# A change to a kernel

A Trainium2 kernel in raw Bass. Each change is traced through the code before it is run; then its result is given, and at the end why.

## The inputs

The reference program's inputs, by name, type and shape:

~~~text
L0_attn_hidden_states: float32 [8, 512, 512]
L0_attn_w_q: float32 [512, 512]
L0_attn_w_kv: float32 [64, 512]
L0_attn_w_proj: float32 [512, 512]
L0_attn_b_proj: float32 [512]
L0_ffn_gate_w: float32 [32, 512]
L0_ffn_gate_bias: float32 [32]
L0_ffn_fc1_w: float32 [256, 512]
L0_ffn_fc2_w: float32 [512, 256]
L0_ffn_w1: float32 [32, 256, 256]
L0_ffn_w2: float32 [32, 256, 256]
L0_ffn_shared_up_w: float32 [1024, 512]
L0_ffn_shared_down_w: float32 [512, 1024]
~~~

## The kernel

This version passes the check below. Parts that the changes do not touch are left out, as marked.

~~~python
import numpy as np
import concourse.bass as bass
from concourse import mybir
from contextlib import ExitStack
F32 = mybir.dt.float32
F32R = mybir.dt.float32r
U32 = mybir.dt.uint32
I32 = mybir.dt.int32
ALU = mybir.AluOpType
ACT = mybir.ActivationFunctionType
AX = mybir.AxisListType
P = 128
B, S, D = 8, 512, 512
T = B * S
TB = S // P
G = T // P
KC = D // P
NH, HD = 16, 32
LAT, INTER, E = 256, 256, 32
# ... lines 20 to 25 left out
FG = LAT + E
FULL_TILES = T * TOPK // P
SLOT_TILES = FULL_TILES + E
SLOTS = SLOT_TILES * P
ROW = LAT + E + 1
SPARE = P
BIG = 3.0e38
BASE = 16
# ... lines 34 to 38 left out
NCONST = _at
def at(i, per, n):
    return i * per + (BASE + n)
def three(pe, out, lhs, rhs, first, last):
    (lh, ll), (rh, rl) = lhs, rhs
    pe.matmul(out, ll, rh, start=first, stop=False)
    pe.matmul(out, lh, rl, start=False, stop=False)
    return pe.matmul(out, lh, rh, start=False, stop=last)
# ... lines 47 to 59 left out
def front(nc, x, consts, fc1g, xnt_hi, xnt_lo, xlat, cst, logits):
    with ExitStack() as ctx:
        def sb(name, shape, dt=F32):
            return ctx.enter_context(nc.sbuf_tensor(name, shape, dt))
        def sem(name):
            return ctx.enter_context(nc.semaphore(name))
        R = 2
        ident = cst[:, COL["ident"]]
# ... lines 68 to 81 left out
        pt = [ctx.enter_context(nc.psum_tensor(f"f_pt{c}", [P, S], F32)) for c in range(KC)]
        pf = [ctx.enter_context(nc.psum_tensor(f"f_pf{i}", [P, S], F32)) for i in range(TB)]
# ... lines 84 to 101 left out
        def first(i):
# ... lines 103 to 122 left out
        def _(act):
# ... lines 124 to 142 left out
            def latent(i, u):
# ... lines 144 to 146 left out
                for t in range(TB):
                    act.wait_ge(fc_done, after(i, u, TB, t + 1))
                    nc.scalar.activation(xl[u % R][:, t, :], pf[t][:, 0:FG], ACT.Copy).then_inc(xl_made, 1)
# ... lines 150 to 155 left out
        def _(pe):
            pe.sem_inc(xnt_done, BASE)
            pe.sem_inc(fc_done, BASE)
            pe.wait_ge(ident_in, 16)
            def turn(i, u):
                pe.wait_ge(lo_made, after(i, u, KC, 0))
                for t in range(TB):
                    pe.wait_ge(xn_made, after(i, u, TB, t + 1))
                    for c in range(KC):
                        mm = pe.transpose(pt[c][:, t * P:(t + 1) * P], xn[:, t, c * P:(c + 1) * P], ident)
                    mm.then_inc(xnt_done, 1)
            def multiply(i, u):
# ... lines 168 to 170 left out
                for t in range(TB):
                    pe.wait_ge(xl_made, after(i, u - 1, TB, t + 1))
                    for c in range(KC):
                        tok = slice(t * P, (t + 1) * P)
                        mm = three(pe, pf[t][:, 0:FG], (hi[u % R][:, c, tok], lo[u % R][:, c, tok]),
                                   (whi[:, c, :], wlo[:, c, :]), c == 0, c == KC - 1)
                    mm.then_inc(fc_done, 1)
            pipeline(pe, ((1, turn), (2, multiply)), B // R, R)
        @block.vector
        def _(dve):
            for s_ in (veps_made, xn_made, lo_made, lg_made, chain):
                dve.sem_inc(s_, BASE)
            NC = 3 * TB
            def statistics(i, u):
# ... lines 185 to 189 left out
                dve.sem_inc(passed, 1)
# ... lines 191 to 194 left out
            def normalise(i, u):
# ... lines 196 to 206 left out
                for t in range(TB):
                    dve.wait_ge(xnt_done, after(i, u, TB, t + 1 - TB))
                    nc.vector.tensor_scalar(xn[:, t, :], xt[u][:, t, :], mv[:, t, 0:1], rstd[:, t:t + 1],
                                            ALU.subtract, ALU.mult).then_inc(xn_made, 1)
            def low(i, u):
                dve.wait_ge(fc_done, after(i, u - R, TB, TB))
                if not first(i):
                    dve.wait_ge(xnt_saved[u % R], stored(i, u - R))
                for c in range(KC):
                    dve.wait_ge(hi_made, after(i, u, KC, c + 1))
                    nc.vector.tensor_tensor(lo[u % R][:, c, :], pt[c][:, :], hi[u % R][:, c, :].bitcast(F32),
                                            ALU.subtract).then_inc(lo_made, 1)
            def copy_logits(i, u):
                for t in range(TB):
                    dve.wait_ge(xl_made, after(i, u, TB, t + 1))
                    nc.vector.tensor_copy(logits[:, bass.ds(i * R * TB + (u * TB + t), 1), :],
                                          xl[u % R][:, t:t + 1, LAT:FG]).then_inc(lg_made, 1)
# ... lines 224 to 230 stand in the diff
        def sem(name):
            return ctx.enter_context(nc.semaphore(name))
        R, W = 4, 2048
        pieces = []
        for dram, hi, lo in halves:
# ... lines 236 to 240 left out
        score = sb("r_score", [P, G, E])
# ... lines 242 to 253 left out
        before = [sb(f"r_before{i}", [P, G, E]) for i in range(2)]
# ... lines 255 to 263 left out
        pt = [ctx.enter_context(nc.psum_tensor(f"r_pt{c}", [P, S], F32)) for c in range(4)]
        landed = [sem(f"r_landed{r}") for r in range(R)]
        hi_made, lo_made, proj_in = sem("r_hi_made"), sem("r_lo_made"), sem("r_proj_in")
        chain, b_in, exp_made, picked_made = sem("r_dve_chain"), sem("r_b_in"), sem("r_exp_made"), sem("r_picked_made")
# ... lines 268 to 272 left out
        def _(sp):
            sp.dma_start(bia[:, :], bias.partition_broadcast(P)).then_inc(b_in, 16)
            for to, src in ((xh, xnt_hi), (xlo, xnt_lo)):
                sp.dma_start(to[:, :, :].bitcast(F32), src[0]).then_inc(x_in, 16)
# ... lines 277 to 280 left out
            sp.dma_start(proj_in_sb, wproj).then_inc(proj_in, 16)
            for halves_of in (xnt_hi, xnt_lo):
                sp.dma_start(halves_of[B], halves_of[0]).then_inc(copied, 16)
            sp.wait_ge(expert_made, 1)
            sp.dma_start(experts_dram.rearrange("(p q) -> p q", p=P), expert_i[:, :]).then_inc(expert_saved, 16)
# ... lines 286 to 290 left out
        def _(pool):
            nc.gpsimd.memset(empty[:, :], 0.0).then_inc(empty_made, 1)
            pool.wait_ge(empty_made, 1)
            nc.gpsimd.tensor_copy(empty[:, ROW - 1:ROW].bitcast(U32), cst[:, COL["spare"]]).then_inc(empty_made, 1)
            pool.wait_ge(empty_made, 2)
            pool.dma_start(xs[FULL_TILES * P:SLOTS, :].rearrange("(a p) r -> p a r", p=P),
                           empty[:, :].unsqueeze(1).broadcast_to([P, E, ROW])).then_inc(tail_sent, 16)
            for k, (dram, hi, lo, n) in enumerate(pieces):
                pool.wait_ge(hi_made, k + 1)
                nc.gpsimd.tensor_tensor(lo, stage[:, k % R, 0:n], hi.bitcast(F32), ALU.subtract).then_inc(lo_made, 1)
# ... lines 301 to 307 stand in the diff
        @block.tensor
        def _(pe):
            pe.wait_ge(picked_made, 1)
            pe.wait_ge(ones_made, 1)
            for h in range(2):
                half_g = slice(h * G // 2, (h + 1) * G // 2)
                pe.matmul(pt[h][:, :], cst[:, COL["tri"]], picked[:, half_g, :], start=True, stop=True)
                pe.matmul(pt[2 + h][:, :], ones[:, :], picked[:, half_g, :], start=True, stop=True).then_inc(counted, 1)
        @block.vector
        def _(dve):
# ... lines 318 to 327 left out
            dve.wait_ge(exp_made, 1)
            dve.wait_ge(b_in, 16)
            link(nc.vector.tensor_scalar(score[:, :, :], score[:, :, :], 1.0, None, ALU.add))
            link(nc.vector.reciprocal(score[:, :, :], score[:, :, :]))
            link(nc.vector.tensor_tensor(biased[:, :, :], score[:, :, :],
# ... lines 333 to 358 left out
            for g in range(G):
                last = nc.vector.max(top8[:, g, :], biased[:, g, :])
            link(last)
            for g in range(G):
                last = nc.vector.match_replace(out=other[:, g, :], in_to_replace=top8[:, g, :],
# ... lines 364 to 366 left out
            dve.sem_inc(picked_made, 1)
# ... lines 368 to 402 left out
            for h in range(2):
                gs = slice(h * G // 2, (h + 1) * G // 2)
                link(nc.vector.tensor_tensor(other[:, gs, :], other[:, gs, :],
                                             pt[h][:, :].rearrange("p (g e) -> p g e", e=E), ALU.add))
            link(nc.vector.scalar_tensor_tensor(out=other[:, :, :], in0=other[:, :, :], scalar=1.0, in1=picked[:, :, :],
                                                op0=ALU.add, op1=ALU.mult))
            for g in range(G):
                last = nc.vector.max(top8[:, g, :], other[:, g, :])
            link(last)
            link(nc.vector.tensor_scalar(slots_sb[:, :, :], top8[:, :, :], -1.0, None, ALU.add))
            link(nc.vector.tensor_tensor(pad[0][:, :], start[:, :], count[:, :], ALU.add))
            link(nc.vector.tensor_scalar(pad[0][:, :], pad[0][:, :], cst[:, COL["lane"]], None, ALU.add))
# ... lines 415 to 418 left out
            link(nc.vector.tensor_copy(pads_sb[:, :], pad[0][:, :]))
            link(nc.vector.tensor_tensor(owner[:, :, :], end[:, :].unsqueeze(1).broadcast_to([P, 3, E]),
                                         cst[:, COL["tile"]].unsqueeze(2).broadcast_to([P, 3, E]), ALU.is_le))
            link(nc.vector.tensor_reduce(expert_f[:, :], owner[:, :, :], AX.X, ALU.add))
            link(nc.vector.tensor_scalar(expert_f[:, :], expert_f[:, :], float(E - 1), None, ALU.min))
            nc.vector.tensor_copy(expert_i[:, :], expert_f[:, :]).then_inc(expert_made, 1)
NSLOT = NH + 1
HC = NH // KC
SHALF = S // 2
# ... lines 428 to 434 stand in the diff
U_ORDER = []
for _s in range(NH):
    U_ORDER.append(f"up{_s}")
    if _s in Q_AT:
        U_ORDER.append(f"q{Q_AT[_s]}")
U_ORDER += ["q0", "kv", "vt"]
QK_AT = {"q1": 0, "q2": 1, "q3": 2, "q0": 3, "kv": 4}
NQK = len(QK_AT)
NU = len(U_ORDER)
U_AT = {n: k for k, n in enumerate(U_ORDER)}
def middle(nc, x, bproj, xnt_hi, xnt_lo, xh, xlo, xlat, wq, wkv, wproj, wup, wdown, cst, weights_sb, slots_sb, pads_sb, empty, xs, sums, partial):
    with ExitStack() as ctx:
        def sb(name, shape, dt=F32):
            return ctx.enter_context(nc.sbuf_tensor(name, shape, dt))
        def sem(name):
            return ctx.enter_context(nc.semaphore(name))
        def pb(name):
            return ctx.enter_context(nc.psum_tensor(name, [P, S], F32))
        ident = cst[:, COL["ident"]]
        mask = cst[:, COL["mask"]]
        tables = {"q": (cst[:, COL["cosq"]], cst[:, COL["sinq"]]), "k": (cst[:, COL["cosk"]], cst[:, COL["sink"]])}
# ... lines 456 to 458 left out
        kv = sb("m_kv", [P, S])
        q = sb("m_q", [P, S])
        rot = sb("m_rot", [P, S])
        qhi = sb("m_qhi", [P, S], F32R)
# ... lines 463 to 474 stand in the diff
        sqhi = sb("m_sqhi", [P, 2, SHALF], F32R)
        sqlo = sb("m_sqlo", [P, 2, SHALF], F32R)
        res = sb("m_res", [P, TB, D])
        bp = sb("m_bp", [P, D])
# ... lines 479 to 481 left out
        psT = [pb(f"m_psT{i}") for i in range(2)]
        psO, psU = pb("m_psO"), pb("m_psU")
        psY = [pb(f"m_psY{i}") for i in range(2)]
        dve_passed, pool_passed, sp_passed = sem("m_dve_passed"), sem("m_pool_passed"), sem("m_sp_passed")
        u_done, s_done, t_done, pv_done = sem("m_u_done"), sem("m_s_done"), sem("m_t_done"), sem("m_pv_done")
# ... lines 487 to 495 stand in the diff
        qs_in = [[sem(f"m_qs_in{u}_{j}") for j in range(HC)] for u in range(2)]
        saved = sem("m_saved")
        row_in = [sem(f"m_row_in{u}") for u in range(2)]
        idx_made = [sem(f"m_idx_made{u}") for u in range(2)]
# ... lines 500 to 504 left out
        def stacked(b, c):
            return b * (2 * NQ) + (16 * BASE + NQ * (c // 2 + c % 2))
# ... lines 507 to 509 left out
        def _(sp):
            def load_tokens(b, h):
                tok = slice(h * SHALF, (h + 1) * SHALF)
                for to, src, landed in ((xh, xnt_hi, xh_in), (xlo, xnt_lo, xlo_in)):
                    sp.dma_start(to[:, :, tok].bitcast(F32),
                                 src[bass.ds(b, 1)].rearrange("a p c s -> (a p) c s")[:, :, tok]).then_inc(landed, 16)
            def stack(b, c, turn):
                sp.wait_ge(hi_made, at(turn, NQK, QK_AT[f"q{c}"] + 1))
                sp.sem_inc(sp_passed, 1)
                sp.wait_ge(s_done, at(b, NH * TB, HC * TB * (c - 1)))
                def move(j, k, src):
                    sp.dma_start(qs[k * HD:(k + 1) * HD, c % 2, j, :].bitcast(F32),
                                 src[j * HD:(j + 1) * HD, :].bitcast(F32)).then_inc(qs_in[c % 2][j], 16)
                for j in range(HC):
# ... lines 524 to 528 left out
            for j in range(HC):
                sp.sem_inc(qs_in[0][j], 16 * BASE - NQ)
                sp.sem_inc(qs_in[1][j], 16 * BASE)
            sp.dma_start(bp[:, :], bproj.partition_broadcast(P)).then_inc(bp_in, 16)
            stack(0, 0, -1)
            with sp.Fori(0, B) as b:
                stack(b, 1, b)
                sp.wait_ge(saved, b * 16 + 16 * BASE)
# ... lines 537 to 539 left out
                sp.wait_ge(u_done, at(b, NU, U_AT["q3"] + 1))
                load_tokens(b + 1, 0)
                stack(b, 3, b)
                sp.wait_ge(u_done, at(b, NU, U_AT["up15"] + 1))
# ... lines 544 to 548 left out
        def _(pool):
            for e in range(E):
                pool.indirect_dma_start(out=xs, out_offset=bass.IndirectOffsetOnAxis(ap=pads_sb[:, e:e + 1], axis=0),
                                        in_=empty[:, :], in_offset=None, bounds_check=SLOTS - 1,
                                        oob_is_err=False).then_inc(pads_sent, 16)
            pool.wait_ge(pads_sent, 16 * E)
            for a in sums:
                pool.dma_start(a[T:T + SPARE, :], empty[:, 0:LAT]).then_inc(zeroed, 16)
            with pool.Fori(0, G // 2) as i:
                for a in sums:
                    pool.dma_start(a[bass.ds(i * 2 * P, 2 * P), :].rearrange("(g p) l -> p g l", p=P),
                                   empty[:, 0:LAT].unsqueeze(1).broadcast_to([P, 2, LAT])).then_inc(zeroed, 16)
                for u in range(2):
                    pool.dma_start(row[u][:, 0:LAT], xlat[bass.ds(i * 2 * P + u * P, P), :]).then_inc(row_in[u], 16)
                    nc.gpsimd.tensor_copy(row[u][:, LAT:LAT + E].unsqueeze(1),
                                          weights_sb[:, bass.ds(i * 2 + u, 1), :]).then_inc(idx_made[u], 1)
                    nc.gpsimd.tensor_copy(row[u][:, ROW - 1:ROW].bitcast(U32),
                                          cst[:, bass.ds(i * 2 + (COL["token"].start + u), 1)]).then_inc(idx_made[u], 1)
                    nc.gpsimd.tensor_copy(idx[u][:, :].unsqueeze(1),
                                          slots_sb[:, bass.ds(i * 2 + u, 1), :]).then_inc(idx_made[u], 1)
                for u in range(2):
                    pool.wait_ge(row_in[u], i * 16 + 16)
                    pool.wait_ge(idx_made[u], i * 3 + 3)
                    pool.sem_inc(pool_passed, 1)
                    for k in range(TOPK):
                        pool.indirect_dma_start(out=xs, out_offset=bass.IndirectOffsetOnAxis(ap=idx[u][:, k:k + 1], axis=0),
                                                in_=row[u][:, :], in_offset=None).then_inc(sent[u], 16)
                for u in range(2):
                    pool.wait_ge(sent[u], i * (16 * TOPK) + 16 * TOPK)
# ... lines 578 to 587 stand in the diff
                if name == "kv":
                    act.wait_ge(v_made, at(b, 1, 0))
                    act.wait_ge(lo_made, at(b, NQK, QK_AT["kv"] + 1 - NQK))
                else:
                    act.wait_ge(lo_made, at(b, NQK, QK_AT[name] if name in ("q2", "q3") else 0 if name == "q1" else QK_AT["q3"] + 1))
                nc.scalar.activation((kv if name == "kv" else q)[:, :], psU[:, :], ACT.Copy).then_inc(qk_copied, 1)
            def high(b, name):
                act.wait_ge(rotated, at(b, NQK, QK_AT[name] + 1))
                if name == "kv":
                    act.wait_ge(s_done, at(b, NH * TB, NH * TB))
                    nc.scalar.activation(ks[:, :], kv[0:96, :], ACT.Copy).then_inc(hi_made, 1)
                else:
                    c = int(name[1:])
                    bb, cc = before(b if c else b + 1, c)
# ... lines 602 to 611 stand in the diff
                    act.wait_ge(s_out, at(b, NH * TB, k + 1))
                    if i == ROWS[0]:
                        act.wait_ge(inv_made, at(b, NH, h - 1))
# ... lines 615 to 630 stand in the diff
                    act.wait_ge(sqhi_made, at(b, NH, s))
                    nc.scalar.activation(relu[:, :], psU[:, 0:SHALF], ACT.Relu).then_inc(relu_made, 1)
                    act.wait_ge(relu_made, at(b, NH, s + 1))
                    act.wait_ge(y_step, at(b, NH, s - 1))
                    nc.scalar.activation(sqhi[:, s % 2, :], relu[:, :], ACT.Square).then_inc(sqhi_made, 1)
                for s in range(NSLOT):
                    t = s - 1
                    if s < NH:
# ... lines 639 to 654 stand in the diff
                        copy_out(b, "q0")
                    if t >= 0 and t % HC == HC - 1:
                        act.wait_ge(pv_done, at(b, NH, t + 1))
                        act.wait_ge(y_done, at(b, 4, 0))
                        nc.scalar.activation(ot[:, t // HC, :], psO[:, :], ACT.Copy).then_inc(o_out, 1)
# ... lines 660 to 665 stand in the diff
            act.wait_ge(saved, 16 * (BASE + B))
        @block.vector
        def _(dve):
            dve.sem_inc(rot_step, BASE - 2 * 3)
# ... lines 670 to 679 stand in the diff
                r_ = rot[0:96, :] if name == "kv" else rot[:, :]
                cos, sin = (a[0:96, :] if name == "kv" else a for a in tables["k" if name == "kv" else "q"])
                if 0 in parts:
                    dve.wait_ge(qk_copied, at(b, NQK, n + 1))
                    dve.wait_ge(rotated, at(b, NQK, n))
                    dve.sem_inc(dve_passed, 1)
                    nc.vector.stream_shuffle(r_, x_, [(i + HD // 2) % HD for i in range(HD)]).then_inc(rot_step, 1)
# ... lines 687 to 692 left out
            def low_part(b, name):
                dve.wait_ge(hi_made, at(b, NQK, QK_AT[name] + 1))
                dve.wait_ge(rotated, at(b, NQK, QK_AT[name] + 1))
                if name == "kv":
                    nc.vector.tensor_tensor(ks[HD:2 * HD, :], kv[HD:2 * HD, :], ks[HD:2 * HD, :].bitcast(F32),
                                            ALU.subtract).then_inc(lo_made, 1)
                else:
                    c = int(name[1:])
                    bb, cc = before(b if c else b + 1, c)
                    for j in range(HC):
# ... lines 703 to 713 stand in the diff
                low_part(-1, name)
            place_values(-1)
            with dve.Fori(0, B) as b:
                def mask_and_min(h, i):
                    k = h * TB + ROWS.index(i)
                    dve.wait_ge(s_done, at(b, NH * TB, k + 1))
                    if i == ROWS[0]:
                        dve.wait_ge(t_done, at(b, 3 * NH, 3 * (h - 1)))
                        dve.wait_ge(exp_done, at(b, NH * TB, TB * (h - 1)))
                        dve.wait_ge(scaled, at(b, NH, h - 1))
                    n = (i + 1) * P
                    dve.sem_inc(dve_passed, 1)
                    nc.vector.tensor_tensor_reduce(out=sc[:, h % 2, SPC[i]:SPC[i] + n], in0=psS[k % 2][:, 0:n],
                                                   in1=mask[:, S - n:S], scale=1.0, scalar=3.0e38, op0=ALU.add,
                                                   op1=ALU.min, accum_out=low[:, h % 2, i:i + 1]).then_inc(s_out, 1)
                def scale(h):
                    dve.wait_ge(exp_done, at(b, NH * TB, TB * (h + 1)))
                    nc.vector.reciprocal(inv[:, h % 2, :], total[:, h % 2, :]).then_inc(inv_made, 1)
                    dve.wait_ge(inv_made, at(b, NH, h + 1))
                    for i in range(TB):
                        cols = sc[:, h % 2, SPC[i]:SPC[i] + (i + 1) * P]
                        last = nc.vector.tensor_scalar(cols, cols, inv[:, h % 2, i:i + 1], None, ALU.mult)
                    last.then_inc(scaled, 1)
                def shared(s):
                    dve.wait_ge(relu_made, at(b, NH, s + 1))
                    dve.wait_ge(sqlo_made, at(b, NH, s))
                    nc.vector.tensor_tensor(sq[:, :], relu[:, :], relu[:, :], ALU.mult).then_inc(sq_made, 1)
                    dve.wait_ge(sq_made, at(b, NH, s + 1))
                    dve.wait_ge(sqhi_made, at(b, NH, s + 1))
# ... lines 743 to 748 stand in the diff
                        dve.wait_ge(res_made, at(b, 1, 1))
                    else:
                        dve.wait_ge(y_out, at(b, 4, k - 1))
                    for i in range(2):
                        r_ = res[:, 2 * (k % 2) + i, :]
                        last = nc.vector.tensor_tensor(r_, psY[i][:, :], r_, ALU.add)
                    last.then_inc(y_out, 1)
                for s in range(NSLOT):
                    t = s - 1
# ... lines 758 to 772 stand in the diff
                        dve.wait_ge(bp_in, 16)
                        nc.vector.tensor_tensor(res[:, :, :], res[:, :, :], bp[:, :].unsqueeze(1).broadcast_to([P, TB, D]),
                                                ALU.add).then_inc(res_made, 1)
                    if s in (8, 16):
                        add_result(s // 8 - 1)
# ... lines 778 to 781 left out
                add_result(2)
                place_values(b)
                add_result(3)
        @block.tensor
        def _(pe):
# ... lines 787 to 793 stand in the diff
                if last.startswith("up"):
                    pe.wait_ge(relu_made, at(b, NH, int(last[2:]) + 1))
                elif last == "vt":
                    pe.wait_ge(v_made, at(b, 1, 1 - back))
                else:
                    pe.wait_ge(qk_copied, at(b, NQK, QK_AT[last] + 1))
            def project(b, name, whi, wlo):
# ... lines 801 to 804 left out
                for c in range(KC):
                    mm = three(pe, psU[:, :], (whi[:, c, :], wlo[:, c, :]), (xh[:, c, :], xlo[:, c, :]),
                               c == 0, c == KC - 1)
                mm.then_inc(u_done, 1)
            def queries(b, n):
                cols = slice(n * P, (n + 1) * P)
                project(b, f"q{n}", wq_hi[:, :, cols], wq_lo[:, :, cols])
            def turn_values(b):
                bank_free(b, "vt")
                pe.wait_ge(rotated, at(b, NQK, QK_AT["kv"] + 1))
                for i in range(TB):
                    mm = pe.transpose(psU[:, i * P:(i + 1) * P], kv[:, i * P:(i + 1) * P], ident)
                mm.then_inc(u_done, 1)
# ... lines 818 to 820 left out
            with pe.Fori(0, B) as b:
                def up(s):
                    tok = slice(s // 8 * SHALF, (s // 8 + 1) * SHALF)
                    cols = slice(s % 8 * P, (s % 8 + 1) * P)
                    bank_free(b, f"up{s}")
                    for c in range(KC):
                        mm = three(pe, psU[:, 0:SHALF], (up_hi[:, c, cols], up_lo[:, c, cols]),
                                   (xh[:, c, tok], xlo[:, c, tok]), c == 0, c == KC - 1)
                    mm.then_inc(u_done, 1)
                def down(s):
                    pe.wait_ge(sqhi_made, at(b, NH, s + 1))
                    pe.wait_ge(sqlo_made, at(b, NH, s + 1))
                    if s % 8 == 0:
                        pe.wait_ge(y_out, at(b, 4, s // 8))
                    for i in range(2):
                        tok = slice(i * P, (i + 1) * P)
                        mm = three(pe, psY[i][:, :], (sqhi[:, s % 2, tok], sqlo[:, s % 2, tok]),
                                   (down_hi[:, s % 8, :], down_lo[:, s % 8, :]), s % 8 == 0, s % 8 == 7)
                    mm.then_inc(y_step, 1)
                    if s % 8 == 7:
                        pe.wait_ge(y_step, at(b, NH, s + 1))
                        pe.sem_inc(y_done, 1)
                def scores(h, i):
                    k = h * TB + ROWS.index(i)
                    c = h // HC
                    if i == ROWS[0]:
                        pe.wait_ge(qs_in[c % 2][h % HC], stacked(b, c))
                        if h == 0:
                            pe.wait_ge(lo_made, at(b, NQK, 0))
                            pe.wait_ge(hi_made, at(b, NQK, 0))
                    pe.wait_ge(s_out, at(b, NH * TB, k - 1))
                    n = max((i + 1) * P, 2 * P)
                    pe.matmul(psS[k % 2][:, 0:n], qs[:, c % 2, h % HC, i * P:(i + 1) * P], ks[:, 0:n],
                              start=True, stop=True).then_inc(s_done, 1)
# ... lines 855 to 890 stand in the diff
                    pe.wait_ge(y_out, at(b, 4, k + 2))
                    for i in range(2):
                        tok = slice((2 * k + i) * P, (2 * k + i + 1) * P)
                        for c in range(KC):
                            mm = pe.matmul(psY[i][:, :], ot[:, c, tok], wproj[:, c, :], start=(c == 0), stop=(c == KC - 1))
                    mm.then_inc(y_done, 1)
                for s in range(NSLOT):
# ... lines 898 to 917 left out
                    if s in Q_AT:
# ... lines 919 to 924 left out
                pe.wait_ge(o_out, at(b, KC, KC))
# ... lines 926 to 928 left out
NR = 16
NY = 4
WR = 2
def experts(nc, w1, w2, cst, experts_dram, xs, sums):
    with ExitStack() as ctx:
        def sb(name, shape, dt=F32):
            return ctx.enter_context(nc.sbuf_tensor(name, shape, dt))
        def sem(name):
            return ctx.enter_context(nc.semaphore(name))
        def pb(name):
            return ctx.enter_context(nc.psum_tensor(name, [P, S], F32))
        ident = cst[:, COL["ident"]]
        W = LC * INTER
# ... lines 942 to 949 left out
        psX, psH, psT, psY = ([pb(f"e_ps{n}{u}") for u in range(2)] for n in "XHTY")
# ... lines 951 to 956 left out
        xt_made, ht_made, relu_made, y_made = sem("e_xt_made"), sem("e_ht_made"), sem("e_relu_made"), sem("e_y_made")
# ... lines 958 to 963 left out
        def first(i, u, n):
            return isinstance(i, int) and i * NR + u < n
        @block.sync
        def _(sp):
            sp.dma_start(table[:, :], experts_dram.rearrange("(a n) -> a n", a=1)).then_inc(table_in, 16)
# ... lines 969 to 971 left out
            for k in range(E):
                cols = slice(k * W, (k + 1) * W)
# ... lines 974 to 1027 left out
        def _(pe):
# ... lines 1029 to 1031 left out
            def turn_x(i, u):
                pe.wait_ge(row_in[u], i * 16 + 16)
                for c in range(LC):
                    mm = pe.transpose(psX[u % 2][:, c * P:(c + 1) * P], row[u % NR][:, c * P:(c + 1) * P], ident)
# ... lines 1036 to 1039 left out
            def product(i, u, w, out, lhs, done):
                e = expert[u % NR]
                for c in range(LC):
                    mm = pe.matmul(out[u % 2][:, 0:INTER], lhs[u % 2][:, c * P:(c + 1) * P],
# ... lines 1044 to 1049 left out
            def turn_h(i, u):
                pe.wait_ge(relu_made, num(i, u, 1))
                for c in range(IC):
                    mm = pe.transpose(psT[u % 2][:, c * P:(c + 1) * P], relu[u % 2][:, c * P:(c + 1) * P], ident)
# ... lines 1054 to 1060 left out
def combine(nc, fc2, cst, sums, partial, out):
    R = 8
    with ExitStack() as ctx:
        def sb(name, shape, dt=F32):
            return ctx.enter_context(nc.sbuf_tensor(name, shape, dt))
        def sem(name):
            return ctx.enter_context(nc.semaphore(name))
        ident = cst[:, COL["ident"]]
# ... lines 1069 to 1073 left out
        psT, psO = ([ctx.enter_context(nc.psum_tensor(f"c_ps{n}{u}", [P, S], F32)) for u in range(2)] for n in "TO")
# ... lines 1075 to 1091 left out
        def _(act):
# ... lines 1093 to 1102 left out
            for u in range(R):
                act.wait_ge(saved[u], 16 * (BASE + G // R))
        @block.vector
        def _(dve):
            dve.sem_inc(y_made, BASE)
            dve.sem_inc(added, BASE)
# ... lines 1109 to 1112 left out
            def add_partial(i, u):
                dve.wait_ge(done, at(i, R, u + 1))
                dve.wait_ge(part_in[u % R], i * 16 + 16 * (u // R + 1))
                nc.vector.tensor_tensor(part[u % R][:, :], psO[u % 2][:, :], part[u % R][:, :], ALU.add).then_inc(added, 1)
            pipeline(dve, ((0, add_sums), (2, add_partial)), G // R, R)
        @block.tensor
        def _(pe):
            pe.sem_inc(turned, BASE)
            pe.sem_inc(done, BASE)
            def turn(i, u):
                pe.wait_ge(y_made, at(i, R, u + 1))
                pe.wait_ge(yt_made, at(i, R, u - 1))
                for c in range(LC):
                    mm = pe.transpose(psT[u % 2][:, c * P:(c + 1) * P], y[u % 2][:, c * P:(c + 1) * P], ident)
                mm.then_inc(turned, 1)
            def multiply(i, u):
# ... lines 1129 to 1132 left out
                for c in range(LC):
                    mm = pe.matmul(psO[u % 2][:, :], yt[u % 2][:, c * P:(c + 1) * P], w[:, c, :],
                                   start=(c == 0), stop=(c == LC - 1))
                mm.then_inc(done, 1)
            pipeline(pe, ((0, turn), (1, multiply)), G // R, R)
def constant_table():
# ... lines 1139 to 1148 left out
    base = ((np.arange(0, HD, 2, dtype=f) + f(0.4 * HD)) / f(1.4 * HD)).astype(f)
    xs = (base[None] ** ((t - S // 2) / f(128))[:, None]).astype(f)
    d = p % HD
    cos, sin, xs = (np.asarray(a[:, d % (HD // 2)].T, np.float64) for a in (np.cos(freqs.astype(np.float64)), np.sin(freqs.astype(np.float64)), xs))
    sign = np.where(d < HD // 2, -1.0, 1.0)[:, None]
    w = float(f(HD ** -0.5))
    c[:, COL["cosq"]], c[:, COL["sinq"]] = -w * cos * xs, -w * sign * sin * xs
    c[:, COL["cosk"]], c[:, COL["sink"]] = w * cos / xs, w * sign * sin / xs
# ... lines 1157 to 1162 left out
def build(nc, x, w_fc1_gate, gate_bias, wq, wkv, wproj, bproj, wup, wdown, w1, w2, wfc2, consts, out):
    xnt_hi = nc.dram_tensor("xnt_hi", (B + 1, P, KC, S), F32, kind="Internal").ap()
    xnt_lo = nc.dram_tensor("xnt_lo", (B + 1, P, KC, S), F32, kind="Internal").ap()
    xlat = nc.dram_tensor("xlat", (T, LAT), F32, kind="Internal").ap()
    slot_rows = nc.dram_tensor("slot_rows", (SLOTS, ROW), F32, kind="Internal").ap()
    experts_dram = nc.dram_tensor("tile_experts", (3 * P,), I32, kind="Internal").ap()
    sums = [nc.dram_tensor(f"sums{u}", (T + SPARE, LAT), F32, kind="Internal").ap() for u in range(2)]
    partial = nc.dram_tensor("partial", (T, D), F32, kind="Internal").ap()
    with ExitStack() as ctx:
        cst = ctx.enter_context(nc.sbuf_tensor("cst", [P, NCONST], F32))
        with ExitStack() as inner:
            def sb(name, shape, dt=F32):
                return inner.enter_context(nc.sbuf_tensor(name, shape, dt))
            weights_sb = sb("weights", [P, G, E])
# ... lines 1177 to 1190 stand in the diff
                   cst, weights_sb, slots_sb, pads_sb, empty, slot_rows, sums, partial)
        experts(nc, w1, w2, cst, experts_dram, slot_rows, sums)
        combine(nc, wfc2, cst, sums, partial, out)
def columns(w, chunks):
    return np.ascontiguousarray(w.reshape(chunks, P, -1).transpose(1, 0, 2).reshape(P, -1))
# ... lines 1196 to 1198 left out
def kernel(L0_attn_hidden_states, L0_attn_w_q, L0_attn_w_kv, L0_attn_w_proj, L0_attn_b_proj, L0_ffn_gate_w,
# ... lines 1200 to 1206 left out
    arrays = {
        "x": np.ascontiguousarray(a(L0_attn_hidden_states).reshape(T, D)),
        "w_fc1_gate": columns(np.concatenate([a(L0_ffn_fc1_w).T, a(L0_ffn_gate_w).T], 1), KC).reshape(P, KC, FG),
        "gate_bias": a(L0_ffn_gate_bias),
        "wq": columns(a(L0_attn_w_q).T, KC),
        "wkv": columns(np.concatenate([kv[:HD], kv[:HD], kv[:HD], kv[HD:]], 0).T, KC),
        "wproj": columns(a(L0_attn_w_proj).T, KC),
# ... lines 1214 to 1227 left out
~~~

## The check

Each version is built for the chip and then run in the instruction-level simulator with its race detector on. The run must end, and the outputs must be finite and agree with the reference within bounds. A version can fail by a data race, a semaphore race, a deadlock, NaN or inf, wrong values, a read of memory that it has not written, or a refusal by the build. The simulator fills memory that was never written with NaN and refuses most reads of bytes that still belong to an earlier tile.

## Change 1, to the kernel above

~~~diff
--- before.py
+++ after.py
@@ -224,7 +224,7 @@
             dve.wait_ge(whi_made, 1)
             nc.vector.tensor_tensor(wlo[:, :, :], wst[:, :, :], whi[:, :, :].bitcast(F32), ALU.subtract).then_inc(wlo_made, 1)
             pipeline(dve, ((0, statistics), (1, low), (0, normalise), (2, copy_logits)), B // R, R)
-def routing(nc, xnt_hi, xnt_lo, xh, xlo, bias, cst, logits, weights_sb, slots_sb, pads_sb, empty, xs, experts_dram, halves, proj_in_sb, wproj):
+def routing(nc, xnt_hi, xnt_lo, xh, xlo, bias, cst, weights_sb, slots_sb, pads_sb, empty, xs, experts_dram, halves, proj_in_sb, wproj):
     with ExitStack() as ctx:
         def sb(name, shape, dt=F32):
             return ctx.enter_context(nc.sbuf_tensor(name, shape, dt))
@@ -301,7 +301,7 @@
             pool.wait_ge(tail_sent, 16)
         @block.scalar
         def _(act):
-            nc.scalar.activation(score[:, :, :], logits[:, :, :], ACT.Exp, scale=-1.0).then_inc(exp_made, 1)
+            nc.scalar.activation(score[:, :, :], weights_sb[:, :, :], ACT.Exp, scale=-1.0).then_inc(exp_made, 1)
             for k, (dram, hi, lo, n) in enumerate(pieces):
                 act.wait_ge(landed[k % R], 16 * (k // R + 1))
                 nc.scalar.activation(hi, stage[:, k % R, 0:n], ACT.Copy).then_inc(hi_made, 1)
@@ -428,7 +428,9 @@
 ROWS = [3, 2, 1, 0]
 SPC = [0, 128, 384, 768]
 NSP = 10 * P
-PTC = {0: (0, 0), 1: (512, 128), 3: (896, 384), 2: (1024, 256)}
+PTC = {0: (0, 0, 0), 1: (1, 0, 128), 3: (1, 384, 384), 2: (0, 0, 256)}
+PTS = {0: slice(0, 512), 1: slice(512, 896), 2: slice(896, 1152)}
+NPT = 1152
 def q_slot(n):
     return (n - 1) * HC
 Q_AT = {q_slot(n): n for n in range(1, KC)}
@@ -463,12 +465,16 @@
         qlo = sb("m_qlo", [P, S], F32R)
         qs = sb("m_qs", [96, 2, HC, S], F32R)
         ks = sb("m_ks", [96, S], F32R)
-        vpad = sb("m_vpad", [P, TB, 7 * HD])
+        vpad_hi = sb("m_vpad_hi", [P, TB - 1, 7 * HD], F32R)
+        vpad_lo = sb("m_vpad_lo", [P, TB - 1, 7 * HD], F32R)
+        vpad3 = sb("m_vpad3", [P, 7 * HD])
         sc = sb("m_sc", [P, 2, NSP])
         low = sb("m_low", [P, 2, TB])
         total = sb("m_total", [P, 2, TB])
         inv = sb("m_inv", [P, 2, TB])
-        pt = sb("m_pt", [P, 2, NSP])
+        pt_hi = sb("m_pt_hi", [P, NPT], F32R)
+        pt_lo = sb("m_pt_lo", [P, NPT], F32R)
+        pt3 = sb("m_pt3", [P, P])
         ot = sb("m_ot", [P, KC, S])
         relu = sb("m_relu", [P, SHALF])
         sq = sb("m_sq", [P, SHALF])
@@ -487,9 +493,11 @@
         y_step, y_done = sem("m_y_step"), sem("m_y_done")
         qk_copied, hi_made = sem("m_qk_copied"), sem("m_hi_made")
         exp_done, relu_made, sqhi_made = sem("m_exp_done"), sem("m_relu_made"), sem("m_sqhi_made")
-        ta_out, tb_out, o_out = sem("m_ta_out"), sem("m_tb_out"), sem("m_o_out")
+        phi_made, p3_made, o_out = sem("m_phi_made"), sem("m_p3_made"), sem("m_o_out")
+        vhi_made = sem("m_vhi_made")
         rot_step, rotated, lo_made, v_made = sem("m_rot_step"), sem("m_rotated"), sem("m_lo_made"), sem("m_v_made")
         s_out, inv_made, scaled = sem("m_s_out"), sem("m_inv_made"), sem("m_scaled")
+        plo_made = sem("m_plo_made")
         sq_made, sqlo_made, res_made, y_out = sem("m_sq_made"), sem("m_sqlo_made"), sem("m_res_made"), sem("m_y_out")
         vpad_clear = sem("m_vpad_clear")
         xh_in, xlo_in, bp_in, res_in = sem("m_xh_in"), sem("m_xlo_in"), sem("m_bp_in"), sem("m_res_in")
@@ -578,10 +586,11 @@
             pool.wait_ge(zeroed, 16 * len(sums) * (1 + G // 2))
         @block.scalar
         def _(act):
-            for s_ in (exp_done, relu_made, sqhi_made, ta_out, tb_out, o_out):
+            for s_ in (exp_done, relu_made, sqhi_made, phi_made, p3_made, o_out):
                 act.sem_inc(s_, BASE)
             act.sem_inc(qk_copied, BASE - 2)
             act.sem_inc(hi_made, BASE - 2)
+            act.sem_inc(vhi_made, BASE - 1)
             act.sem_inc(saved, 16 * BASE)
             def copy_out(b, name):
                 act.wait_ge(u_done, at(b, NU, U_AT[name] + 1))
@@ -602,10 +611,18 @@
                     for j in range(HC):
                         act.wait_ge(qs_in[cc % 2][j], stacked(bb, cc))
                     nc.scalar.activation(qhi[:, :], q[:, :], ACT.Copy).then_inc(hi_made, 1)
+            def high_values(b):
+                act.wait_ge(u_done, at(b, NU, U_AT["vt"] + 1))
+                act.wait_ge(pv_done, at(b, NH, NH))
+                nc.scalar.activation(vpad_hi[:, :, 3 * HD:4 * HD],
+                                     psU[:, :].rearrange("p (t n) -> p t n", n=P)[:, 0:TB - 1, 3 * HD:4 * HD],
+                                     ACT.Copy).then_inc(vhi_made, 1)
+            act.wait_ge(vpad_clear, 3)
             for name in ("q0", "kv"):
                 copy_out(-1, name)
             for name in ("q0", "kv"):
                 high(-1, name)
+            high_values(-1)
             with act.Fori(0, B) as b:
                 def exps(h, i):
                     k = h * TB + ROWS.index(i)
@@ -615,16 +632,17 @@
                     cols = sc[:, h % 2, SPC[i]:SPC[i] + (i + 1) * P]
                     nc.scalar.activation(cols, cols, ACT.Exp, bias=low[:, h % 2, i:i + 1], scale=-1.0,
                                          accum_out=total[:, h % 2, i:i + 1]).then_inc(exp_done, 1)
-                def tb(h):
-                    act.wait_ge(t_done, at(b, 3 * NH, 3 * h + 2))
-                    nc.scalar.activation(pt[:, h % 2, 512:1024], psT[1][:, :], ACT.Copy).then_inc(tb_out, 1)
-                def ta(h, c):
-                    act.wait_ge(t_done, at(b, 3 * NH, 3 * h + (1 if c == 0 else 3)))
-                    if c == 0:
-                        act.wait_ge(pv_done, at(b, NH, h - 1))
-                        nc.scalar.activation(pt[:, h % 2, 0:512], psT[0][:, :], ACT.Copy).then_inc(ta_out, 1)
-                    else:
-                        nc.scalar.activation(pt[:, h % 2, 1024:1280], psT[0][:, 0:256], ACT.Copy).then_inc(ta_out, 1)
+                def high_probs(h, j):
+                    order = (0, 1, 2).index(j)
+                    act.wait_ge(t_done, at(b, 3 * NH, 3 * h + order + 1))
+                    if j == 0:
+                        act.wait_ge(pv_done, at(b, NH, h))
+                        act.wait_ge(plo_made, at(b, 3 * NH, 3 * h))
+                    n = S - PTC[j][2]
+                    last = nc.scalar.activation(pt_hi[:, PTS[j]], psT[PTC[j][0]][:, 0:n], ACT.Copy)
+                    last.then_inc(phi_made, 1)
+                    if j == 1:
+                        nc.scalar.activation(pt3[:, :], psT[1][:, n:S], ACT.Copy).then_inc(p3_made, 1)
                 def shared(s):
                     act.wait_ge(u_done, at(b, NU, U_AT[f"up{s}"] + 1))
                     act.wait_ge(sq_made, at(b, NH, s))
@@ -639,16 +657,16 @@
                         for i in ROWS[:3]:
                             exps(s, i)
                     if t >= 0:
-                        ta(t, 0)
-                        tb(t)
+                        high_probs(t, 0)
+                        high_probs(t, 1)
                     if s < NH:
                         exps(s, ROWS[3])
                     if s < NH:
                         shared(s)
+                    if t >= 0:
+                        high_probs(t, 2)
                     if s - 2 in Q_AT:
                         high(b, f"q{Q_AT[s - 2]}")
-                    if t >= 0:
-                        ta(t, 2)
                     if s in Q_AT:
                         copy_out(b, f"q{Q_AT[s]}")
                     if s == NH:
@@ -660,6 +678,7 @@
                 copy_out(b, "kv")
                 for name in ("q0", "kv"):
                     high(b, name)
+                high_values(b)
                 act.wait_ge(y_out, at(b, 4, 4))
                 act.dma_start(partial[bass.ds(b * S, S), :].rearrange("(i p) d -> p i d", p=P),
                               res[:, :, :]).then_inc(saved, 16)
@@ -670,10 +689,11 @@
             dve.sem_inc(rotated, BASE - 2)
             dve.sem_inc(lo_made, BASE - 2)
             dve.sem_inc(v_made, BASE - 1)
-            for s_ in (s_out, inv_made, scaled, sq_made, sqlo_made, res_made, y_out):
+            for s_ in (s_out, inv_made, scaled, plo_made, sq_made, sqlo_made, res_made, y_out):
                 dve.sem_inc(s_, BASE)
-            nc.vector.memset(vpad[:, :, :], 0.0).then_inc(vpad_clear, 1)
-            dve.wait_ge(vpad_clear, 1)
+            for a in (vpad_hi[:, :, :].bitcast(F32), vpad_lo[:, :, :].bitcast(F32), vpad3[:, :]):
+                nc.vector.memset(a, 0.0).then_inc(vpad_clear, 1)
+            dve.wait_ge(vpad_clear, 3)
             def rotate(b, name, parts=(0, 1)):
                 n = QK_AT[name]
                 x_ = kv[0:96, :] if name == "kv" else q[:, :]
@@ -703,11 +723,12 @@
                         dve.wait_ge(qs_in[cc % 2][j], stacked(bb, cc))
                     nc.vector.tensor_tensor(qlo[:, :], q[:, :], qhi[:, :].bitcast(F32), ALU.subtract).then_inc(lo_made, 1)
             def place_values(b):
-                dve.wait_ge(u_done, at(b, NU, U_AT["vt"] + 1))
+                dve.wait_ge(vhi_made, at(b, 1, 1))
                 dve.wait_ge(pv_done, at(b, NH, NH))
-                nc.vector.tensor_copy(vpad[:, :, 3 * HD:4 * HD],
-                                      psU[:, :].rearrange("p (t n) -> p t n", n=P)[:, :, 3 * HD:4 * HD]
-                                      ).then_inc(v_made, 1)
+                v = psU[:, :].rearrange("p (t n) -> p t n", n=P)[:, :, 3 * HD:4 * HD]
+                nc.vector.tensor_copy(vpad3[:, 3 * HD:4 * HD], v[:, TB - 1, :])
+                nc.vector.tensor_tensor(vpad_lo[:, :, 3 * HD:4 * HD], v[:, 0:TB - 1, :],
+                                        vpad_hi[:, :, 3 * HD:4 * HD].bitcast(F32), ALU.subtract).then_inc(v_made, 1)
             for name in ("q0", "kv"):
                 rotate(-1, name)
             for name in ("q0", "kv"):
@@ -743,6 +764,14 @@
                     dve.wait_ge(y_step, at(b, NH, s - 1))
                     nc.vector.tensor_tensor(sqlo[:, s % 2, :], sq[:, :], sqhi[:, s % 2, :].bitcast(F32),
                                             ALU.subtract).then_inc(sqlo_made, 1)
+                def low_probs(h, j):
+                    dve.wait_ge(phi_made, at(b, 3 * NH, 3 * h + j + 1))
+                    if j == 0:
+                        dve.wait_ge(pv_done, at(b, NH, h))
+                    if j == 1:
+                        dve.wait_ge(p3_made, at(b, NH, h + 1))
+                    nc.vector.tensor_tensor(pt_lo[:, PTS[j]], psT[PTC[j][0]][:, 0:S - PTC[j][2]],
+                                            pt_hi[:, PTS[j]].bitcast(F32), ALU.subtract).then_inc(plo_made, 1)
                 def add_result(k):
                     dve.wait_ge(y_done, at(b, 4, k + 1))
                     if k < 2:
@@ -758,15 +787,19 @@
                     if s < NH:
                         for i in ROWS:
                             mask_and_min(s, i)
+                    if t >= 0:
+                        low_probs(t, 0)
+                        low_probs(t, 1)
+                    if s < NH:
+                        shared(s)
+                    if t >= 0:
+                        low_probs(t, 2)
+                    if s < NH:
+                        scale(s)
                     if s - 1 in Q_AT:
                         rotate(b, f"q{Q_AT[s - 1]}", (0,))
                     if s - 2 in Q_AT:
                         rotate(b, f"q{Q_AT[s - 2]}", (1,))
-                    if s < NH:
-                        shared(s)
-                    if s < NH:
-                        scale(s)
-                    if s - 2 in Q_AT:
                         low_part(b, f"q{Q_AT[s - 2]}")
                     if s == 4:
                         dve.wait_ge(res_in, b * 16 + 16)
@@ -787,7 +820,7 @@
             for s_ in (s_done, t_done, pv_done, y_step, y_done):
                 pe.sem_inc(s_, BASE)
             pe.sem_inc(u_done, BASE - 3)
-            pe.wait_ge(vpad_clear, 1)
+            pe.wait_ge(vpad_clear, 3)
             def bank_free(b, name):
                 k = U_AT[name]
                 last, back = (U_ORDER[k - 1], 0) if k else (U_ORDER[-1], 1)
@@ -855,36 +888,32 @@
                 def transposes(h, g):
                     if g == 0:
                         pe.wait_ge(scaled, at(b, NH, h + 1))
-                        pe.wait_ge(ta_out, at(b, 2 * NH, 2 * h))
-                        todo = [(0, 0, i) for i in range(4)]
-                    elif g == 1:
-                        pe.wait_ge(tb_out, at(b, NH, h))
-                        todo = [(1, 1, i) for i in range(1, 4)] + [(1, 3, 3)]
-                    else:
-                        pe.wait_ge(ta_out, at(b, 2 * NH, 2 * h + 1))
-                        todo = [(0, 2, i) for i in range(2, 4)]
-                    for bank, j, i in todo:
-                        first, query = PTC[j]
-                        to = (first + i * P - query) % 512
-                        mm = pe.transpose(psT[bank][:, to:to + P], sc[:, h % 2, SPC[i] + j * P:SPC[i] + (j + 1) * P], ident)
+                        pe.wait_ge(plo_made, at(b, 3 * NH, 3 * h))
+                    elif g == 2:
+                        pe.wait_ge(plo_made, at(b, 3 * NH, 3 * h + 1))
+                    for j in (1, 3) if g == 1 else (g,):
+                        bank, first, query = PTC[j]
+                        for i in range(j, TB):
+                            to = first + i * P - query
+                            mm = pe.transpose(psT[bank][:, to:to + P], sc[:, h % 2, SPC[i] + j * P:SPC[i] + (j + 1) * P], ident)
                     mm.then_inc(t_done, 1)
                 def values(h, key_tiles):
                     if h % HC == 0:
                         pe.wait_ge(o_out, at(b, KC, h // HC))
                     if h == 0:
                         pe.wait_ge(v_made, at(b, 1, 0))
+                        pe.wait_ge(vhi_made, at(b, 1, 0))
                     for j in key_tiles:
-                        if j == 0:
-                            pe.wait_ge(ta_out, at(b, 2 * NH, 2 * h + 1))
-                        elif j == 1:
-                            pe.wait_ge(tb_out, at(b, NH, h + 1))
-                        elif j == 2:
-                            pe.wait_ge(ta_out, at(b, 2 * NH, 2 * h + 2))
-                        first, query = PTC[j]
                         place = (HC - 1 - h % HC) * HD
-                        mm = pe.matmul(psO[:, query:S], vpad[:, j, place:place + P],
-                                       pt[:, h % 2, first:first + S - query],
-                                       start=(h % HC == 0 and j == 0), stop=(h % HC == HC - 1 and j == 2))
+                        cols = slice(place, place + P)
+                        out = psO[:, PTC[j][2]:S]
+                        if j == 3:
+                            pe.wait_ge(p3_made, at(b, NH, h + 1))
+                            pe.matmul(out, vpad3[:, cols], pt3[:, :], start=False, stop=False)
+                        else:
+                            pe.wait_ge(plo_made, at(b, 3 * NH, 3 * h + j + 1))
+                            mm = three(pe, out, (vpad_hi[:, j, cols], vpad_lo[:, j, cols]), (pt_hi[:, PTS[j]], pt_lo[:, PTS[j]]),
+                                       h % HC == 0 and j == 0, h % HC == HC - 1 and j == 2)
                     if j == 2:
                         mm.then_inc(pv_done, 1)
                 def attention_result(k):
@@ -1177,14 +1206,13 @@
             slots_sb = sb("slots", [P, G, TOPK], U32)
             pads_sb = sb("pads", [P, E], U32)
             empty = sb("empty", [P, ROW])
-            logits = sb("logits", [P, G, E])
-            front(nc, x, consts, w_fc1_gate, xnt_hi, xnt_lo, xlat, cst, logits)
+            front(nc, x, consts, w_fc1_gate, xnt_hi, xnt_lo, xlat, cst, weights_sb)
             halves = {n: tuple(sb(f"{n}_{h}", [P, w.shape[1]], F32R) for h in ("hi", "lo"))
                       for n, w in (("wq", wq), ("wkv", wkv), ("wup", wup), ("wdown", wdown))}
             halves = {n: tuple(a[:, :] for a in pair) for n, pair in halves.items()}
             proj = sb("proj", [P, KC, D])
             xh, xlo = (sb(n, [P, KC, S], F32R) for n in ("xh", "xlo"))
-            routing(nc, xnt_hi, xnt_lo, xh, xlo, gate_bias, cst, logits, weights_sb, slots_sb, pads_sb, empty, slot_rows, experts_dram,
+            routing(nc, xnt_hi, xnt_lo, xh, xlo, gate_bias, cst, weights_sb, slots_sb, pads_sb, empty, slot_rows, experts_dram,
                     [(w, *halves[n]) for n, w in (("wkv", wkv), ("wq", wq), ("wup", wup), ("wdown", wdown))],
                     proj[:, :, :].rearrange("p c n -> p (c n)"), wproj)
             middle(nc, x, bproj, xnt_hi, xnt_lo, xh, xlo, xlat, halves["wq"], halves["wkv"], proj, halves["wup"], halves["wdown"],
~~~

### Trace

1. Hunks, in order.
- `routing` loses `logits`; its Exp now reads `weights_sb`.
- `PTC` becomes (bank, first, query). `PTS` and `NPT` = 1152 are new.
- `vpad` splits into `vpad_hi`, `vpad_lo` (3 tiles, F32R) and `vpad3`. `pt` splits into single-buffered `pt_hi`, `pt_lo` and `pt3`.
- `ta_out`/`tb_out` give way to `phi_made`, `p3_made`, `plo_made`, `vhi_made`.
- ACT: `high_values` and `high_probs` are added, `ta` and `tb` removed, slot order changed.
- DVE: three memsets, a split `place_values`, `low_probs`; both rotate parts move behind `shared` and `scale`.
- PE: `vpad_clear` 3, new waits in `transposes` and `values`, `three` on psO.
- `build`: `logits` is gone and `front` fills `weights_sb`.

2. Logits in `weights_sb`. Both are [P, G, E] F32. `front` writes them through `copy_logits` before `routing`. Could `routing` overwrite them before Exp reads them? The printed DVE code does `dve.wait_ge(exp_made, 1)` before touching `score`, and expert weights need scores. Lines 318 to 327, 333 to 358, 364 to 366 and 368 to 402 are left out, so the exact write is unseen. Nothing printed writes `weights_sb` earlier.

3. Space. Old bytes per partition: vpad 3584, pt 10240, logits 4096, total 17920. New: vpad_hi and vpad_lo 5376, vpad3 896, pt_hi and pt_lo 9216, pt3 512, total 16000. Use shrinks by 1920.

4. Geometry. j=0: bank 0, i=0..3 at columns 0..511. j=1: bank 1, `to = 128i - 128`, i=1..3, columns 0..383. j=3: 384+384-384 = 384, columns 384..511. j=2: bank 0, columns 0..255. `high_probs` reads `n = S - query` = 512, 384, 256, matching the `PTS` widths. `pt3` takes psT[1] 384:512, width 128. Outputs `psO[:, query:S]` have the same widths.

5. V setup counts. `vhi_made` starts at 15; `high_values(-1)` raises it to 16. `place_values(-1)` waits at(-1,1,1) = 16. `values` at b=0 waits 16. After `high_values(0)` it is 17, and `place_values(0)` waits 17. `high_values(-1)` waits `u_done` at(-1,NU,NU) = 16, reached from BASE-3 by three projections, and `pv_done` 16, its start value. All agree.

6. Can the memsets clobber ACT's values in `vpad_hi`? ACT has `act.wait_ge(vpad_clear, 3)` and only DVE increments that semaphore, so all three memsets are over. The untouched columns are zeros, so no NaN enters the padding.

7. psU reuse. ACT reads psU in `high_values`, DVE in `place_values`. Same bank at the same time? DVE waits `vhi_made` first. PE's next writer waits `v_made` in `bank_free`, which follows both. The `vpad3` copy has no increment of its own, but the `tensor_tensor` behind it on the same strict-FIFO engine carries `v_made`; the same idiom (`last.then_inc`) orders several DVE writes elsewhere. Overwriting V in the next batch waits on `pv_done` at NH on both engines.

8. psT reuse. `transposes(h,1)` has no wait at all now: can it overwrite bank 1 while head h-1 is read? For h=5, g=0 waits `plo_made` at 48b+16+15, so all three low_probs of head 4 are complete. `low_probs(4,1)` itself waited `p3_made`, so the `pt3` read is over too. g=0 precedes g=1 given ACT's count 3h+1, 3h+2. g=2 waits 3h+1: bank 0 has been read by `low_probs(h,0)`, which followed ACT through `phi_made`. Closed.

9. Two-engine reads of one bank. Bank 0, j=0: DVE waits phi 3h+1. Bank 1: DVE waits phi 3h+2 and `p3_made` h+1, so ACT's second read is over. Bank 0, j=2: ACT waits t_done 3h+3, which lies behind `plo_made` 3h+1; DVE then waits phi 3h+3. No overlap.

10. Single-buffered `pt_hi`. For h=0, b=0, ACT waits pv_done 16 and plo 16, both start values. For h=7 it waits pv 16b+23, so heads 0..6 are consumed, and plo 16+48b+21, so DVE has read them. The j=1 and j=2 writes and `pt3` follow on the same queue. `pt_lo` waits pv_done h at j=0. For b=1, h=0 the waits are pv 32 and plo 64, exactly what batch 0 leaves. Closed.

11. Readers in `values`. j=0,1,2 wait plo 3h+j+1, which implies the matching phi. j=3 waits `p3_made` h+1. At h=0 `v_made` and `vhi_made` cover `vpad_hi`, `vpad_lo`, `vpad3`. `start` is true only on the first product of head h%4==0, j=0, over all 512 columns, so later narrower products accumulate on set bits. `mm` is bound in the j==2 branch, where `pv_done` is incremented.

12. Legality. `low_probs` has one PSUM input and one SBUF input, legal for VectorE; writes go to SBUF. The F32R operands come in hi/lo pairs like the passing `hi`/`lo`. The memset goes through `.bitcast(F32)` into an F32R tensor; the Trainium skill does not say whether a builder objects. The values are exact zeros.

13. Deadlock, ACT against DVE in slot s. ACT: three exps, hp(t,0), hp(t,1), last exp, shared, hp(t,2), high. DVE: four masks, lp(t,0), lp(t,1), shared, lp(t,2), scale, rotates, low_part. lp(t,2) needs hp(t,2), behind ACT shared, which needs `sq_made` of s-1: present. DVE shared needs relu and sqhi of s, which ACT gives without lp(t,2). Scale needs all exps, already ahead. `high` needs part 1 of the rotation, which DVE reaches after scale. No cycle.

14. Deadlock with PE. `transposes(t,2)` now needs lp(t,0), behind all four masks of head s, so all four scores of s must be issued first. Earlier ACT reached `ta` after three. Also hp(t,0) needs `values(t-1)` finished. Lines 898 to 917 hold PE's order and are left out. `values(t,2)` already depended on ACT shared(s), itself behind all four exps, so only g=2 and the early value tiles are exposed. No printed line closes this.

15. Slot 16 and batch end. At s=16 only head 15's pieces run; `copy_out` q0 follows hp(15,2), as its old counterpart did. `high_values(b)` needs only vt and pv_done; `place_values(b)` then runs and `add_result(3)` after it. ACT waits y_out 4 only afterwards. No cycle among the printed lines.

16. Weighing. Counts, banks, shapes and space close on printed lines. The riskiest new access is the reuse of psT[1] by `transposes(h,1)` with no wait of its own, closed by `pe.wait_ge(plo_made, at(b, 3 * NH, 3 * h))` together with DVE's `p3_made` wait. The remaining doubt is PE's unseen slot order, where a deadlock is possible. The forecast is that the version passes.

Verdict before the run: it passes the check (chance of passing: 82 in 100).

### Result

The version passed the check.

## Why change 1 passed

A near version deadlocked:

~~~text
DeadlockException: Deadlock detected!
simulate(): machine quiescent with 18 timeline(s) still parked — deadlock:
  core 0 I-1345: parked on SemWait { wait: SyncWait { sync_type: semaphore, id: 151, ant_name: Some("m_hi_made"), wait_mode: sem_ge_reg, wait_value: None, wait_reg: Some("SP_tmp_1342") }, receive_overhead_ns: 0 }
  core 0 I-2781: parked on SemWait { wait: SyncWait { sync_type: semaphore, id: 155, ant_name: Some("m_phi_made"), wait_mode: sem_ge_reg, wait_value: None, wait_reg: Some("DVE_tmp_2778") }, receive_overhead_ns: 7 }
[cut]
~~~

From that version to this one:

~~~diff
--- before.py
+++ after.py
@@ -664,8 +664,8 @@
                     if s < NH:
                         shared(s)
+                    if t >= 0:
+                        high_probs(t, 2)
                     if s - 2 in Q_AT:
                         high(b, f"q{Q_AT[s - 2]}")
-                    if t >= 0:
-                        high_probs(t, 2)
                     if s in Q_AT:
                         copy_out(b, f"q{Q_AT[s]}")
~~~

The order most easily broken is the one between ACT's `high_probs(t, 2)` and `high`. On DVE, `low_probs(t, 2)` waits on `phi_made` at 3h + 3. It stands ahead of `rotate(b, ..., (1,))`, whose result `high` needs through `act.wait_ge(rotated, at(b, NQK, QK_AT[name] + 1))`. ACT must therefore copy the third piece before it enters `high`, and the placement of `high_probs(t, 2)` above `high(b, f"q{Q_AT[s - 2]}")` does that.

The near version has the two swapped. At s = 2, where q1 meets t = 1, ACT waits in `high` for `rotated`. The rotation is queued on DVE behind `low_probs(1, 2)`, which waits for `phi_made`. That increment is queued on ACT behind `high`.

The message shows DVE parked on `m_phi_made` and SP parked on `m_hi_made`, which matches `stack` waiting for the high half. ACT's own parked wait is in the cut part, so the closing link is likely rather than printed.

The rule comes from the code: each engine issues in order, and no wait may depend on an increment queued behind it. No bank, count or address changes between the two versions.

On a chip. No chip run of this version is shown, and a pass in the simulator leaves that open.

The trace in hindsight. The forecast was right. Step 13 decided it: it sets the two slot orders side by side and finds `high` behind hp(t,2) and part 1 of the rotation after lp(t,2), the order that the near version breaks. Step 5 slips in "by three projections": of q0, kv and vt, the third is `turn_values`; the three increments and the 16 stand. Steps 2 and 14 rested on left-out lines, the routing code and PE's slot order. The pass settles both for the simulator, and also step 12's doubt about the `.bitcast(F32)` memset at the build.

To carry over. When a change adds a producer and consumer pair across two in-order engines that already exchange data the other way, write both issue orders for a slot where all the pieces occur, and check that each wait's increment is not queued behind a wait that depends on it.
